# A change to a kernel

A Trainium2 kernel in raw Bass. Each change is traced through the code before it is run; then its result is given, and at the end why.

## The inputs

The reference program's inputs, by name, type and shape:

~~~text
x: float32 [2, 2048, 512]
ctx_768: float32 [2, 128, 384]
g_xattn: float32 [2]
g_ffn: float32 [2]
L0_xattn_Wq: float32 [512, 512]
L0_xattn_bq: float32 [512]
L0_xattn_Wkv: float32 [1024, 384]
L0_xattn_bkv: float32 [1024]
L0_xattn_Wo: float32 [512, 512]
L0_xattn_bo: float32 [512]
L0_ffn_w_router: float32 [512]
L0_ffn_W_qkv: float32 [1536, 512]
L0_ffn_W_out: float32 [512, 512]
L0_ffn_g1: float32 [512]
L0_ffn_g2: float32 [512]
L0_ffn_W1: float32 [1365, 512]
L0_ffn_W2: float32 [1365, 512]
L0_ffn_W3: float32 [512, 1365]
L1_xattn_Wq: float32 [512, 1024]
L1_xattn_Wk: float32 [384, 1024]
L1_xattn_Wv: float32 [384, 1024]
L1_xattn_Wo: float32 [1024, 512]
L1_xattn_bo: float32 [512]
L1_ffn_w1: float32 [2048, 512]
L1_ffn_conv_w: float32 [2048, 1, 3]
L1_ffn_conv_b: float32 [2048]
L1_ffn_w2: float32 [512, 2048]
~~~

## The kernel

This version passes the check below. Parts that the changes do not touch are left out, as marked.

~~~python
from contextlib import ExitStack, contextmanager
import numpy as np
import concourse.bass as bass
from concourse import mybir
ALU = mybir.AluOpType
ACT = mybir.ActivationFunctionType
AX = mybir.AxisListType
F32 = mybir.dt.float32
F32R = mybir.dt.float32r
BF16 = mybir.dt.bfloat16
I8 = mybir.dt.int8
I32 = mybir.dt.int32
P = 128
NB = 2
S = 2048
D = 512
KD = D // P
# ... lines 18 to 21 left out
TILE = 512
SUB = TILE // P
LAPS = S // TILE
STEPS = NB * LAPS
# ... lines 26 to 33 left out
MC = DH2 // P
BN = 6
LN_EPS = 1e-5
# ... lines 37 to 40 left out
def stage_semaphores(nc, prefix):
    handles = []
    def sem(name):
        handles.append(nc.alloc_semaphore(name=prefix + name))
        return handles[-1]
    yield sem
    nc.clear_and_free_semaphores(handles)
    nc.all_engine_barrier()
def need(eng, sem, value):
    if not (isinstance(value, int) and value <= 0):
        eng.wait_ge(sem, value)
# ... lines 52 to 54 left out
def run_steps(eng, step, ahead, front=1):
# ... lines 56 to 69 left out
def tile_view(x):
    return x.rearrange("(b n c p) d -> b n p c d", b=NB, c=SUB, p=P)
def constants(nc, ctx, io):
    c = {}
    def sb(name, shape, dt):
        c[name] = ctx.enter_context(nc.sbuf_tensor(name, shape, dt))
        return c[name]
    ident, identb = sb("ident", [P, P], F32), sb("identb", [P, P], BF16)
    ones = sb("ones", [P, P], F32)
    pick = sb("pick", [P, HG, P], BF16)
    half = sb("minus_half", [P, SUB], F32)
    graw, gates = sb("gates_raw", [P, 4], F32), sb("gates", [P, 4], F32)
    made, loaded = ctx.enter_context(nc.semaphore("const_made")), ctx.enter_context(nc.semaphore("gates_loaded"))
# ... lines 83 to 110 left out
def context_tensors(nc, ctx, L):
    sb = lambda n, s, d: ctx.enter_context(nc.sbuf_tensor(L["name"] + n, s, d))
    kh, kl = (sb(n, [P, L["inner"] // P, NB, CTX], F32R) for n in ("k_high", "k_low"))
    return kh, kl, sb("V", [P, NB, L["inner"]], F32)
class ContextStage:
    def __init__(self, nc, ctx, sem, io, L, kept_tensors, banks, side=None):
        sb = lambda n, s: ctx.enter_context(nc.sbuf_tensor(L["name"] + n, s, F32, side=side))
        inner, MT = L["inner"], L["inner"] // P
        self.io, self.L, self.banks = io, L, banks
        self.kh, self.kl, self.V = kept_tensors
        self.cT, self.wk, self.wv = sb("ctxT", [P, KC, NB * CTX]), sb("wk", [P, KC, inner]), sb("wv", [P, KC, inner])
        self.kT = sb("kT", [P, MT, NB, CTX])
        if L["bias"]:
            self.bk, self.bv = sb("bk", [P, MT]), sb("bv", [P, inner])
        self.loaded, self.made, self.kept_k, self.kept_v, self.high, self.low = (
            sem("kv_" + n) for n in ("loaded", "made", "kept_k", "kept_v", "high", "low"))
        self.MT, self.NV = MT, NB * (inner // TILE)
        self.n_loads = 5 if L["bias"] else 3
    def load(self, sp):
        rows = lambda x: x.rearrange("(k p) n -> p k n", p=P)
        io, L = self.io, self.L
# ... lines 132 to 173 left out
    def keep_v(self, act, parts=None):
# ... lines 175 to 185 left out
    sb = lambda n, s, d=F32: ctx.enter_context(nc.sbuf_tensor("S_" + n, s, d, side="right"))
# ... lines 187 to 193 left out
def narrow_attention(nc, io, cst, L, chosen):
    dh, inner = L["dh"], L["inner"]
    QT = inner // P
    name = L["name"]
    scale = float(dh) ** -0.5
    tg = cst["gates"][:, L["gate"]:L["gate"] + 1]
    tgf = cst["gates"][:, 2:3]
    CHUNKS = NB * NC
    SLOTS = GROUPS * STEPS
    with stage_semaphores(nc, name) as sem, ExitStack() as ctx, ExitStack() as main:
        sb = lambda n, s, d=F32: main.enter_context(nc.sbuf_tensor(name + n, s, d))
        keep = lambda n, s, d=F32: ctx.enter_context(nc.sbuf_tensor(name + n, s, d, side="right"))
        wo, wr = keep("wo", [P, QT, D]), keep("w_router", [P, D])
        R, N2 = ([keep(f"{n}{i}", [P, SUB, D]) for i in range(2)] for n in ("res", "xn2_"))
        oT_last = keep("oT1", [P, QT, TILE])
        junk = keep("junk", [P, D])
# ... lines 210 to 219 left out
        kh, kl, V = context_tensors(nc, main, L)
        wqh, wql = sb("wq_high", [P, KD, inner], F32R), sb("wq_low", [P, KD, inner], F32R)
        bq, bo = sb("bq", [P, QT]), sb("bo", [P, D])
        X = sb("x", [P, SUB, D])
# ... lines 224 to 226 left out
        oT = [sb("oT0", [P, QT, TILE]), oT_last]
        wq = oT_last[:, :, :].rearrange("p q n -> p (q n)").rearrange("p (k n) -> p k n", k=KD)
        pr = sb("probs", [P, HG, TILE])
        rz = sb("rz", [P, TILE])
        stats, mv = sb("stats", [P, SUB, BN]), sb("mv", [P, SUB, 2])
        var, rstd = sb("var", [P, SUB]), sb("rstd", [P, SUB])
# ... lines 233 to 236 left out
        SC = ctx.enter_context(nc.psum_tensor(name + "SC", [P, HG, TILE], F32))
        with ExitStack() as early:
            stage = ContextStage(nc, early, sem, io, L, (kh, kl, V), [SC[:, i, :] for i in range(HG)], side="right")
# ... lines 240 to 242 left out
        PJ = ctx.enter_context(nc.psum_tensor(name + "PJ", [P, TILE], F32))
        TX = ctx.enter_context(nc.psum_tensor(name + "TX", [P, KD, P], F32))
        OB = ctx.enter_context(nc.psum_tensor(name + "OB", [P, TILE], F32))
        ZB = ctx.enter_context(nc.psum_tensor(name + "ZB", [P, TILE], F32))
# ... lines 247 to 255 left out
        stored = [sem(f"stored{i}") for i in range(2)]
# ... lines 257 to 265 left out
        w_mm, fin, biased = sem("out_made"), sem("x_added"), sem("res_biased")
# ... lines 267 to 272 left out
        part, ranked, hots, found, id_kept, id_ok = (sem(n) for n in (
            "rank_parts", "ranked", "hot_ready", "tokens_found", "tokens_kept", "idx_ready"))
# ... lines 275 to 294 left out
        def store(sp, n):
            par = n % 2
            sp.wait_ge(p_xn, SUB * (n + 1))
            sp.dma_start(xn_dr[n // LAPS, n % LAPS], N2[par][:, :, :]).then_inc(stored[par], 16)
            sp.wait_ge(p_done, SUB * (n + 1))
            sp.dma_start(out_dr[n // LAPS, n % LAPS], R[par][:, :, :]).then_inc(stored[par], 16)
# ... lines 301 to 305 left out
            pool.tensor_tensor(rstd2[:, one_col], var2[:, one_col], cst["minus_half"][:, 0:1], ALU.pow).then_inc(p_rs, 1)
# ... lines 307 to 370 left out
        def project_out(pe, n, c, part, parts):
            if part == 0:
                pe.wait_ge(o_ok, QT * (n + 1))
            for k in range(part * QT // parts, (part + 1) * QT // parts):
                mm = pe.matmul(out_bank(n, c), oT[n % 2][:, k, c * P:(c + 1) * P], wo[:, k, :],
                               start=k == 0, stop=k == QT - 1)
            if part == parts - 1:
                mm.then_inc(w_mm, 1)
# ... lines 379 to 509 left out
                pool.tensor_tensor(rstd[:, :], var[:, :], cst["minus_half"][:, :], ALU.pow).then_inc(ln_rs, 1)
# ... lines 511 to 544 left out
            def keep_xT(n, c):
                act.wait_ge(x_tr, SUB * n + c + 1)
                need(act, x_lo, SUB * n + c - 1)
                act.activation(xt[c % 2][:, :, :], TX[:, :, :], ACT.Copy).then_inc(x_te, 1)
                act.wait_ge(x_te, SUB * n + c + 1)
                if c == 0:
                    need(act, q_mm, QT * n)
                act.activation(xh[:, :, c * P:(c + 1) * P], xt[c % 2][:, :, :], ACT.Copy).then_inc(x_hi, 1)
# ... lines 553 to 786 left out
        def finish(stage, prefetch):
            tiles = {SLOTS + 4: range(0, 3), SLOTS + 5: range(3, 4), SLOTS + 6: range(4, 6), SLOTS + 7: range(6, 9),
                     SLOTS + 8: range(9, stage.MT + stage.NV)}
            with nc.Block() as block:
# ... lines 791 to 835 left out
                def _(dve):
                    for s in range(SLOTS, VIRTUAL):
                        add_out(dve, s)
                        score(dve, s)
                        compare(dve, s)
                        choose(dve, s)
# ... lines 842 to 848 stand in the diff
    HT = P // dh
# ... lines 850 to 873 stand in the diff
        stats, mv = sb("stats", [P, SUB, BN]), sb("mv", [P, SUB, 2])
        var, rstd = sb("var", [P, SUB]), sb("rstd", [P, SUB])
        mx = sb("mx", [P, SUB, HG])
# ... lines 877 to 906 stand in the diff
        sp_passed, dve_passed = sem("sp_passed"), sem("dve_passed")
        x_in, r_in = sem("x_in"), [sem(f"r_in{i}") for i in range(2)]
        wq_hi, wq_lo = sem("wq_high"), sem("wq_low")
        stored = [sem(f"stored{i}") for i in range(2)]
        wo_sc, wo_hi, wo_lo, bo_ok, m2z = (sem(n) for n in ("wo_scaled", "wo_high", "wo_low", "bo_scaled", "m2_zeroed"))
# ... lines 912 to 918 left out
        o_ok, o_hi, o_lo = sem("o_divided"), sem("oT_high"), sem("oT_low")
        z_ln, z_ex, z_t = sem("z_ln"), sem("rz_guess"), sem("z_times_guess")
        w_mm, fin, biased = sem("out_made"), sem("x_added"), sem("res_biased")
# ... lines 922 to 941 left out
        def unit(n, half, c):
            return UNITS * n + SUB * half + c
        block = ctx.enter_context(nc.Block())
        @block.sync
        def _(sp):
# ... lines 947 to 971 left out
            def store(lap, par):
                n = 2 * lap + par
                wait_apart(sp, p_done, SUB * (n + 1), sp_passed)
                sp.dma_start(out_dr[par, lap], R[par][:, :, :]).then_inc(stored[par], 16)
                if post == "route":
                    sp.dma_start(tile_view(io["xn2_d"])[par, lap], N2[par][:, :, :]).then_inc(stored[par], 16)
                    sp.dma_start(io["scores_d"].rearrange("(b n c p) -> b n p c", b=NB, c=SUB, p=P)[par, lap],
                                 rt[par][:, :], allow_slow_non_contiguous=True).then_inc(stored[par], 16)
                else:
                    sp.dma_start(padded_tile_view(io["xq_d"])[par, lap], N2[par][:, :, :]).then_inc(stored[par], 16)
                    sp.dma_start(io["rs_d"][:, 1:S + 1].rearrange("b (n c p) -> b n p c", c=SUB, p=P)[par, lap],
                                 rt[par][:, :], allow_slow_non_contiguous=True).then_inc(stored[par], 16)
            def step(lap, par):
                n = 2 * lap + par
                wait_apart(sp, stored[par], 48 * (lap + 1), sp_passed)
                sp.dma_start(R[par][:, :, :], x_dr[par, lap]).then_inc(r_in[par], 16)
                if not is_last(lap, par, 2):
                    wait_apart(sp, x_tr, SUB * (n + 2), sp_passed)
                    load_x(lap + 1, par)
# ... lines 991 to 999 stand in the diff
            if post == "quantise":
                pool.memset(zb, 0.0).then_inc(zeroed, 1)
                pool.memset(zf, 0.0).then_inc(zeroed, 1)
            def ln_rstd(n):
                pool.wait_ge(ln_var, n + 1)
                pool.tensor_tensor(rstd[:, :], var[:, :], cst["minus_half"][:, :], ALU.pow).then_inc(ln_rs, 1)
# ... lines 1006 to 1013 left out
            def post_rstd(n, c):
                pool.wait_ge(p_var, SUB * n + c + 1)
                pool.tensor_tensor(rstd2[:, c:c + 1], var2[:, c:c + 1], cst["minus_half"][:, 0:1], ALU.pow)\
                    .then_inc(p_rs, 1)
# ... lines 1018 to 1024 left out
            if stage:
                stage.low_k(pool)
            ln_rstd(1)
            pool.wait_ge(b_in, 48 if post == "route" else 32)
            pool.tensor_scalar(bo[:, :], bo[:, :], tg, None, ALU.mult).then_inc(bo_ok, 1)
            pool.wait_ge(bo_ok, 1)
# ... lines 1031 to 1037 stand in the diff
                for j in range(GROUPS):
                    turn_x = j == 1 and not last
# ... lines 1040 to 1058 left out
                    if not first:
                        for back, half, c, bank in out_units(lap, par, j):
# ... lines 1061 to 1068 stand in the diff
                act.wait_ge(x_tr, SUB * n + c + 1)
                need(act, x_lo, SUB * n + c - 1)
                act.activation(xt[c % 2][:, :, :], TX[:, :, :], ACT.Copy).then_inc(x_te, 1)
                act.wait_ge(x_te, SUB * n + c + 1)
                if c == 0:
                    need(act, q_mm, QT * n)
                act.activation(xh[:, :, c * P:(c + 1) * P], xt[c % 2][:, :, :], ACT.Copy).then_inc(x_hi, 1)
# ... lines 1076 to 1084 left out
            def guess_rz(n, j):
# ... lines 1086 to 1090 left out
                act.activation(rz[:, :], rz[:, :], ACT.Exp, scale=-1.0).then_inc(z_ex, 1)
            def split_wo(part):
                act.wait_ge(b_in, 48 if post == "route" else 32)
                for k in range(part * QT // 2, (part + 1) * QT // 2):
# ... lines 1095 to 1101 stand in the diff
                act.activation(oh[i][:, m, :], of[:, :] if QG == 1 else OB[:, :], ACT.Copy).then_inc(o_hi, 1)
            act.preload_act_table_set("natural_log_exp_and_others")
            for c in range(SUB):
                keep_xT(0, c)
# ... lines 1106 to 1156 left out
        def _(pe):
# ... lines 1158 to 1166 left out
            def project_q(n, m, bank=PJ, banks=1):
                pe.wait_ge(x_hi, SUB * (n + 1))
                pe.wait_ge(x_lo, SUB * (n + 1))
                need(pe, q_ev, QT * n + m + 1 - banks)
                for k in range(KD):
                    for w, x in ((wqh, xh), (wql, xh), (wqh, xl)):
# ... lines 1173 to 1182 stand in the diff
            def scores_for_max(n, par, j):
                pe.wait_ge(q_ev, QT * n + QG * (j + 1))
                for t in range(QG):
                    i = QG * j + t
                    for c in range(SUB):
                        toks = slice(c * P, (c + 1) * P)
# ... lines 1189 to 1218 left out
            def step(lap, par):
# ... lines 1220 to 1222 left out
                for j in range(GROUPS):
# ... lines 1224 to 1262 left out
                    more = j < GROUPS - 1 or not last
                    if more and (QG > 1 or first):
                        turn_maxima(GROUPS * n + j + 1)
# ... lines 1266 to 1272 stand in the diff
                                pe.wait_ge(z_r, GROUPS * n + j + 1)
# ... lines 1274 to 1277 left out
                        elif c == 2:
                            pe.wait_ge(x_te, SUB * STEPS if last else SUB * (n + 2))
# ... lines 1280 to 1293 stand in the diff
                        transpose_x(n + 1, 2)
                        transpose_x(n + 1, 3)
                    elif turn_x and QG == 1:
                        transpose_x(n + 1, 3)
# ... lines 1298 to 1308 stand in the diff
                dve.wait_ge(x_in, 16 * (n + 1))
                for c in range(SUB):
                    dve.bn_stats(stats[:, c, :], X[:, c, :]).then_inc(ln_st, 1)
# ... lines 1312 to 1321 left out
            def add_out(n, par, half, c, bank):
                u = unit(n, half, c)
                dve.wait_ge(w_mm, u + 1)
                if half == 0:
                    dve.wait_ge(biased, SUB * n + c + 1)
                else:
                    dve.wait_ge(fin, u + 1 - SUB)
                dve.tensor_tensor(R[par][:, c, :], bank, R[par][:, c, :], ALU.add).then_inc(fin, 1)
            def measure(n, par, c):
                dve.wait_ge(fin, unit(n, QG - 1, c) + 1)
                dve.bn_stats(st2[:, c, :], R[par][:, c, :]).then_inc(p_st, 1)
                wait_apart(dve, p_st, SUB * n + c + 1, dve_passed)
                dve.bn_aggr(mv2[:, c, :], st2[:, c, :]).then_inc(p_mv, 1)
                dve.wait_ge(p_mv, SUB * n + c + 1)
                dve.tensor_scalar(var2[:, c:c + 1], mv2[:, c, 1:2], LN_EPS, None, ALU.add).then_inc(p_var, 1)
# ... lines 1337 to 1420 left out
            def step(lap, par):
# ... lines 1422 to 1425 left out
                for j in range(GROUPS):
# ... lines 1427 to 1451 left out
                    if QG == 1 and not first and j:
                        finish(*back1, j - 1)
# ... lines 1454 to 1456 left out
                        low_o(n, j, 1)
# ... lines 1458 to 1467 stand in the diff
              x="x1_d", out="x3_d", post="quantise")
# ... lines 1469 to 1488 left out
WH = WP // 2
WW = DH2 * D // P // WH
def weight_buffers(nc, ctx, sem, mean):
    sb = lambda n, s, d=F32: ctx.enter_context(nc.sbuf_tensor("W_" + n, s, d))
    return {"raw": [sb(f"raw{i}", [P, WW]) for i in range(2)], "whole": [sb(f"whole{i}", [P, WW], BF16) for i in range(2)],
            "tot": sb("tot", [P, WP]), "sums": sb("sums", [P, 2]), "inv": sb("inv", [P, 2]), "mean": mean,
            "magic": sb("magic", [P, 1]),
            "loaded": [sem(f"w_loaded{i}") for i in range(2)], "stored": [sem(f"w_stored{i}") for i in range(2)],
            **{n: sem("w_" + n) for n in ("summed", "spread", "folded", "means", "inverse", "rounded", "capped",
                                          "ready", "magic_ok")}}
# ... lines 1499 to 1501 left out
        parts = DH2 // WW
# ... lines 1503 to 1518 left out
    dve.tensor_scalar(wb["mean"][:, :], wb["sums"][:, :], 1.0 / (DH2 * D), 1e-5, ALU.mult, ALU.max)\
# ... lines 1520 to 1527 left out
    raw = wb["raw"][i % 2][:, :]
# ... lines 1529 to 1538 left out
def choice_layer(nc, io, cst, context, mean, chosen, narrow, finish, banks):
    NS = NB * HALVES
    HD = D // H
    QT = D // P
    scale = float(HD) ** -0.5
    tgf = cst["gates"][:, 2:3]
    with stage_semaphores(nc, "C_") as sem, ExitStack() as ctx:
        sb = lambda n, s, d=F32: ctx.enter_context(nc.sbuf_tensor("C_" + n, s, d))
# ... lines 1547 to 1564 left out
        ss, rs = sb("ss", [P, NS]), sb("rs", [P, NS])
        PS = ctx.enter_context(nc.psum_tensor("C_PS", [P, 8, TILE], F32))
# ... lines 1567 to 1580 left out
            pool.tensor_tensor(rs[:, :], ss[:, :], cst["minus_half"][:, 0:NS], ALU.pow).then_inc(sc, 1)
# ... lines 1582 to 1587 left out
        stat, ve, sc, out, turned, kept = (sem("1" + n) for n in ("stat", "var", "rstd", "normed", "turned", "hT"))
        made, ev, q_low, kz_zero = sem("qkv_made"), sem("qkv_kept"), sem("q_low"), sem("kz_zeroed")
# ... lines 1590 to 1593 left out
        kT, V = kv[:, 0:QT, :], kv[:, QT:2 * QT, :]
# ... lines 1595 to 1643 left out
        oT = hT
# ... lines 1645 to 1649 left out
        OB, ZB, MB = PS[:, 4, 0:CAP], PS[:, 4, CAP:2 * CAP], 5
# ... lines 1651 to 1766 left out
        made, added, based = sem("o_made"), sem("o_added"), sem("o_based")
        stat, ve, sc, out, turned, kept = (sem("3" + n) for n in ("stat", "var", "rstd", "normed", "turned", "hT"))
# ... lines 1769 to 1870 left out
def shape_constants():
    i = np.arange(P)
    tok = np.zeros((P, NB * S // P, 2), np.float32)
    tok[:, :, 0], tok[:, :, 1] = np.arange(NB * S // P)[None, :], i[:, None]
# ... lines 1875 to 1877 left out
    return {"c_following": (i[None, :] >= i[:, None]).astype(np.float32), "c_tok": tok, "c_masks": masks,
# ... lines 1879 to 1885 stand in the diff
        MP, NBUF, LAG, FOLD = MC // 2, 4, 2, 4
        w1q, w2q = sb("w1q", [P, KD, DH2], BF16), sb("w2q", [P, MC, D], BF16)
        cw, cb = sb("cw", [P, MC, 3]), sb("cb", [P, MC])
        XQ = [sb(f"xq{i}", [P, SUB, D], BF16) for i in range(2)]
        XT = [sb(f"xT{i}", [P, KD, TILE], BF16) for i in range(2)]
        RS = [sb(f"rs{i}", [P, TILE]) for i in range(2)]
        R = [sb(f"res{i}", [P, SUB, D]) for i in range(2)]
        HQ, XH = sb("hq", [2 * STEPS, D], BF16), sb("xh", [P, KD, 2 * STEPS], BF16)
# ... lines 1894 to 1900 stand in the diff
        mg = sb("mean_gate", [P, 1])
        f2 = [sb(f"f2_{i}", [P, SUB]) for i in range(2)]
        pb = lambda n, s, d=F32: ctx.enter_context(nc.psum_tensor("E_" + n, s, d))
        HP, YT = pb("HP", [P, 2, 2, TILE]), pb("YT", [P, SUB, 2, P])
        SBK, OP = pb("SB", [P, TILE]), pb("OP", [P, TILE])
        TX = SBK[:, :].bitcast(BF16).rearrange("p (k n) -> p k n", n=TILE)
# ... lines 1907 to 1912 stand in the diff
        x_tr, x_te = sem("x_transposed"), sem("xT_ready")
        h_mm, h_s, h_halo = sem("h_made"), sem("h_scaled"), sem("h_edges")
        tl, ce, co, t0, t2, sil = (sem(n) for n in ("tap_left", "centre_even", "centre_odd", "taps_added", "tap_right", "silu"))
        y_tr, amk, a2_ok, un_ok, ru_ok, f_ok = (sem(n) for n in (
            "y_turned", "amax_pair", "token_max", "unit_ok", "ru_ok", "f_ok"))
        sp_mm, q8, qb, o_mm, o_ok = sem("ru_spread"), sem("y_int8"), sem("y_bf16"), sem("out_made"), sem("out_added")
        QUANT, CAST, OUT, ADD = (4, 5, 6, 7), (5, 6, 7, 0), (7, 1, 3, 5), (6, 0, 2, 4)
        r_dr, out_dr = tile_view(io["x3_d"]), tile_view(io["out"])
        xq_dr = padded_tile_view(io["xq_d"])
        left = io["xq_d"][:, 0:S, :].rearrange("b (n r) d -> b n r d", r=TILE)[:, :, 0, :]
        right = io["xq_d"][:, 2:S + 2, :].rearrange("b (n r) d -> b n r d", r=TILE)[:, :, TILE - 1, :]
# ... lines 1924 to 1928 left out
        def _(sp):
            def load_rows(n):
                sp.dma_start(XQ[n % 2][:, :, :], xq_dr[n % 2, n // 2]).then_inc(xq_in[n % 2], 16)
            def load_units(n):
                sp.dma_start(RS[n % 2][:, :], rs_c[n % 2, n // 2].to_broadcast([P, TILE])).then_inc(rs_in[n % 2], 16)
            def store(n):
                if n < STEPS - 1:
                    sp.wait_ge(o_ok, SUB * (n + 1))
                    sp.dma_start(out_dr[n % 2, n // 2], R[n % 2][:, :, :]).then_inc(stored[n % 2], 16)
                else:
# ... lines 1939 to 1955 stand in the diff
            for n in range(2, STEPS + 1):
                if n < STEPS:
                    sp.wait_ge(x_tr, 2 * (n - 1))
                    load_rows(n)
                    sp.wait_ge(h_s, MP * (n - 1))
# ... lines 1961 to 1971 left out
        def _(pe):
            identb, ident = cst["identb"], cst["ident"]
            def turn(n, half):
                need(pe, x_te, 2 * n + half)
                need(pe, q8, SUB * (n - 2))
                pe.wait_ge(xq_in[n % 2], 16 * (n // 2 + 1))
                for i, k in enumerate((2 * half, 2 * half + 1)):
                    for c in range(SUB):
                        mm = pe.transpose(TX[:, i, c * P:(c + 1) * P], XQ[n % 2][:, c, k * P:(k + 1) * P], identb[:, :])
                mm.then_inc(x_tr, 1)
# ... lines 1982 to 1988 left out
            def project_in(n, p):
# ... lines 1990 to 1993 left out
                for e in range(2):
                    m = 2 * p + e
                    for k in range(KD):
                        mm = pe.matmul(HP[:, i % 2, e, :], w1q[:, k, m * P:(m + 1) * P], XT[n % 2][:, k, :],
# ... lines 1998 to 2003 stand in the diff
                    mm = pe.matmul(OP[:, :], yb[:, k, c * P:(c + 1) * P], w2q[:, k, :], start=k == 0, stop=k == MC - 1)
                mm.then_inc(o_mm, 1)
# ... lines 2006 to 2012 left out
            def spread(n):
                pe.wait_ge(ru_ok, n + 1)
                pe.wait_ge(x_te, 2 * min(n + 3, STEPS))
                need(pe, q8, SUB * n)
# ... lines 2017 to 2040 stand in the diff
                    if 1 <= n <= STEPS and p == FOLD + 1:
                        spread(n - 1)
                    if p in OUT:
                        done = n - 1 if p == MP - 1 else n - 2
# ... lines 2045 to 2047 left out
        def _(pool):
            def halo(n, p):
                i, t = MP * n + p, n % 2 * LAPS + n // 2
# ... lines 2051 to 2056 stand in the diff
            halo(0, 0)
            for n in range(STEPS):
                for p in range(MP):
                    i = MP * n + p
# ... lines 2061 to 2072 left out
        def _(act):
            def keep_xT(n, half):
                act.wait_ge(x_tr, 2 * n + half + 1)
                act.activation(XT[n % 2][:, 2 * half:2 * half + 2, :], TX[:, :, :], ACT.Copy).then_inc(x_te, 1)
            def to_bf16(n, c):
                act.wait_ge(q8, SUB * n + c + 1)
                need(act, o_mm, SUB * (n - 1) + c + 1)
                toks = slice(c * P, (c + 1) * P)
                act.activation(yb[:, :, toks], y8[:, :, toks], ACT.Copy).then_inc(qb, 1)
            def products(n, p):
# ... lines 2083 to 2085 left out
                act.activation(U[i % 2][:, 1, :], hs[i % NBUF][:, 1, 1:TILE + 1], ACT.Copy,
                               scale=cw[:, 2 * p + 1, 1:2]).then_inc(co, 1)
# ... lines 2088 to 2093 stand in the diff
                act.activation(Y[n % 2][:, m, :], hs[i % NBUF][:, 1, 0:TILE], ACT.Identity,
                               bias=cb[:, m:m + 1], scale=cw[:, m, 0:1]).then_inc(tl, 1)
            def unit_out(n):
                act.wait_ge(un_ok, n + 1)
                need(act, o_ok, SUB * (n - 1))
                act.activation(f2[n % 2][:, :], un[:, :], ACT.Copy, scale=mg[:, :]).then_inc(f_ok, 1)
            def silu(i):
# ... lines 2101 to 2111 stand in the diff
                for p in range(MP):
                    i = MP * n + p
# ... lines 2114 to 2126 left out
        def _(dve):
            def scale(n, p):
                i = MP * n + p
                dve.wait_ge(h_mm, i + 1)
                if p == 0:
                    dve.wait_ge(rs_in[n % 2], 16 * (n // 2 + 1))
                need(dve, t2, 2 * (i - NBUF + 1))
                dve.tensor_tensor(hs[i % NBUF][:, :, 1:TILE + 1], HP[:, i % 2, :, :],
                                  RS[n % 2][:, :].rearrange("p (a t) -> p a t", a=1).to_broadcast([P, 2, TILE]),
                                  ALU.mult).then_inc(h_s, 1)
# ... lines 2137 to 2159 left out
            def quantise(n, c):
                dve.wait_ge(sp_mm, n + 1)
                need(dve, qb, SUB * (n - 1) + c + 1)
                toks = slice(c * P, (c + 1) * P)
                dve.tensor_tensor(y8[:, :, toks], Y[n % 2][:, :, toks],
                                  SBK[:, toks].rearrange("p (a t) -> p a t", a=1).to_broadcast([P, MC, P]),
                                  ALU.mult).then_inc(q8, 1)
            def add_out(n, c):
                dve.wait_ge(o_mm, SUB * n + c + 1)
                dve.wait_ge(r_in[n % 2], 16 * (n // 2 + 1))
                dve.wait_ge(f_ok, n + 1)
                dve.scalar_tensor_tensor(out=R[n % 2][:, c, :], in0=OP[:, :], scalar=f2[n % 2][:, c:c + 1],
                                         in1=R[n % 2][:, c, :], op0=ALU.mult, op1=ALU.add).then_inc(o_ok, 1)
# ... lines 2173 to 2178 stand in the diff
            dve.tensor_tensor(hh[:, :, :], hb, rsh[:, :].rearrange("p (a t) -> p a t", a=1)
                              .to_broadcast([P, MC, 2 * STEPS]), ALU.mult).then_inc(hh_ok, 1)
            for n in range(STEPS + 2):
                for p in range(MP):
# ... lines 2183 to 2194 left out
                    if p in ADD:
                        done = n - 1 if p == ADD[0] else n - 2
                        if 0 <= done < STEPS:
                            add_out(done, ADD.index(p))
_OUT_SHAPE = (NB, S, D)
def program(nc, io):
# ... lines 2201 to 2215 stand in the diff
    nc = _bacc.Bacc("TRN2", target_bir_lowering=False, num_devices=1)
# ... lines 2217 to 2229 left out
~~~

## The check

Each version is built for the chip and then run in the instruction-level simulator with its race detector on. The run must end, and the outputs must be finite and agree with the reference within bounds. A version can fail by a data race, a semaphore race, a deadlock, NaN or inf, wrong values, a read of memory that it has not written, or a refusal by the build. The simulator fills memory that was never written with NaN and refuses most reads of bytes that still belong to an earlier tile. The race detector takes semaphore waits and drains, with what follows from them, as order. Queue order serves between TensorE's matmuls and transposes, except in the row-tile case below; on another engine it does not order a compute instruction's write after an earlier compute instruction's read, whatever the distance. It also counts as data races, when nothing orders them, two engines on one PSUM bank and 32-partition quadrant, reads included; two matmuls from different row tiles of one tiling mode into one bank and quadrant; and two Pool instructions in which different Q7 cores both read or both write the same 16 partitions, the cores being counted from each operand's start partition. A wait on an engine's compute instruction covers its earlier compute instructions. Most reads of SBUF or PSUM bytes last written under another tensor's name are refused, padding included.

## Change 1, to the kernel above

~~~diff
--- before.py
+++ after.py
@@ -842,7 +842,8 @@
                     stage.low_k(dve)
         spare_banks = [SC[:, HG - 1, :], TXF, PJ[:, :]]
         yield finish, spare_banks
-def wide_attention(nc, io, cst, L, context=None):
+@contextmanager
+def wide_attention(nc, io, cst, L, context):
     dh, inner = L["dh"], L["inner"]
     QT = inner // P
     QG = QT // GROUPS
@@ -850,24 +851,26 @@
     name = L["name"]
     scale = float(dh) ** -0.5
     tg = cst["gates"][:, L["gate"]:L["gate"] + 1]
-    with stage_semaphores(nc, name) as sem, ExitStack() as ctx:
+    with stage_semaphores(nc, name) as sem, ExitStack() as kept, ExitStack() as ctx:
         sb = lambda n, s, d=F32: ctx.enter_context(nc.sbuf_tensor(name + n, s, d))
-        kh, kl, V = context or context_tensors(nc, ctx, L)
+        keep = lambda n, s, d=F32: kept.enter_context(nc.sbuf_tensor(name + n, s, d, side="right"))
+        kh, kl, V = context
         RING, OT = 2 * QG, QT // QG
         wqh, wql = sb("wq_high", [P, KD, inner], F32R), sb("wq_low", [P, KD, inner], F32R)
-        woh, wol = sb("wo_high", [P, QT, D], F32R), sb("wo_low", [P, QT, D], F32R)
+        woh, wol = ([make(f"wo_{part}{i}", [P, OT, D], F32R) for i, make in enumerate((sb, keep))] for part in ("high", "low"))
         bq, bo = sb("bq", [P, QT]), sb("bo", [P, D])
         X = sb("x", [P, SUB, D])
-        R = [sb(f"res{i}", [P, SUB, D]) for i in range(2)]
+        R = [make(f"res{i}", [P, SUB, D]) for i, make in enumerate((sb, keep))]
         xt = [sb(f"xT{i}", [P, KD, P]) for i in range(2)]
         xh, xl = sb("xT_high", [P, KD, TILE], F32R), sb("xT_low", [P, KD, TILE], F32R)
         qh, ql = sb("q_high", [P, RING, TILE], F32R), sb("q_low", [P, RING, TILE], F32R)
+        N2 = [make(f"xq_{i}", [P, SUB, D], BF16) for i, make in enumerate((sb, keep))]
+        rt = [make(f"rs{i}", [P, SUB]) for i, make in enumerate((sb, keep))]
         with ExitStack() as raw:
-            sr = lambda n, s: raw.enter_context(nc.sbuf_tensor(name + n, s, F32))
-            wq, wo = sr("wq_raw", [P, 2 * OT * TILE]), sr("wo_raw", [P, QT, D])
-            wq = wq[:, 0:KD * inner].rearrange("p (k n) -> p k n", k=KD)
-        oT = sb("oT", [P, 2, 2, OT, TILE], F32R)
-        oh, ol = [oT[:, i, 0, :, :] for i in range(2)], [oT[:, i, 1, :, :] for i in range(2)]
+            wq = raw.enter_context(nc.sbuf_tensor(name + "wq_raw", [P, KD, inner], F32))[:, :, :]
+            wo = raw.enter_context(nc.sbuf_tensor(name + "wo_raw", [P, QT, D], F32, side="right"))
+        oT = [make(f"oT{i}", [P, 2, OT, TILE], F32R) for i, make in enumerate((sb, keep))]
+        oh, ol = [oT[i][:, 0, :, :] for i in range(2)], [oT[i][:, 1, :, :] for i in range(2)]
         of = sb("o", [P, TILE]) if QG == 1 else None
         pr = sb("probs", [P, HG, TILE])
         rz = sb("rz", [P, TILE])
@@ -877,30 +880,20 @@
         m2 = sb("m2", [P, SUB, P], BF16)
         mT = sb("mT", [P, TILE], BF16)
         post = L["post"]
-        if post == "route":
-            wr = sb("w_router", [P, D])
-            N2 = [sb(f"xn2_{i}", [P, SUB, D]) for i in range(2)]
-            rt = [sb(f"router{i}", [P, SUB]) for i in range(2)]
-            junk = sb("junk", [P, D])
-            tgf = cst["gates"][:, 2:3]
-        else:
-            N2 = [sb(f"xq_{i}", [P, SUB, D], BF16) for i in range(2)]
-            N8, xn = sb("xq8", [P, D], I8), sb("xn2", [P, D])
-            am = sb("amax", [P, SUB])
-            ra = sb("ramax", [P, SUB])
-            rt = [sb(f"rs{i}", [P, SUB]) for i in range(2)]
-            zb, zf = N2[1][0:1, 0, :], rt[1][0:1, 0:1]
-            zeroed, edges = sem("zeroed"), sem("edges")
+        N8, xn = sb("xq8", [P, D], I8), sb("xn2", [P, D])
+        am = sb("amax", [P, SUB])
+        ra = sb("ramax", [P, SUB])
+        zb, zf = N2[1][0:1, 0, :], rt[1][0:1, 0:1]
+        zeroed, edges = sem("zeroed"), sem("edges")
         st2, mv2 = sb("stats2", [P, SUB, BN]), sb("mv2", [P, SUB, 2])
         var2, rstd2 = sb("var2", [P, SUB]), sb("rstd2", [P, SUB])
         SC = ctx.enter_context(nc.psum_tensor(name + "SC", [P, HG, TILE], F32))
         PJ = ctx.enter_context(nc.psum_tensor(name + "PJ", [P, TILE], F32))
-        stage = None if context else ContextStage(nc, ctx, sem, io, L, (kh, kl, V), SC)
+        stage = None
         TX = ctx.enter_context(nc.psum_tensor(name + "TX", [P, KD, P], F32))
         OB = ctx.enter_context(nc.psum_tensor(name + "OB", [P, TILE], F32))
         ZB = ctx.enter_context(nc.psum_tensor(name + "ZB", [P, TILE], F32))
         first_banks = (PJ, OB, ZB)
-        last_banks = (ZB[:, :], PJ[:, :])
         TXF = TX[:, :, :].rearrange("p k n -> p (k n)")
         mps = SC[:, HG - 1, 0:TILE // 2].bitcast(BF16)
         w_in, b_in = sem("w_in"), sem("b_in")
@@ -991,9 +984,7 @@
                 if not (isinstance(lap, int) and n == 0):
                     store(lap - 1 + par, par ^ 1)
             run_steps(sp, step, 2)
-            store(LAPS - 1, 1)
-            for par in range(2):
-                sp.wait_ge(stored[par], 48 * (LAPS + 1))
+            sp.wait_ge(stored[0], 48 * (LAPS + 1))
         @block.gpsimd
         def _(pool):
             pool.memset(m2[:, :, :], 0.0).then_inc(m2z, 1)
@@ -1031,7 +1022,7 @@
             def low_wo(part):
                 for k in range(part * QT // 2, (part + 1) * QT // 2):
                     pool.wait_ge(wo_hi, k + 1)
-                    pool.tensor_tensor(wol[:, k, :], wo[:, k, :], woh[:, k, :].bitcast(F32), ALU.subtract).then_inc(wo_lo, 1)
+                    pool.tensor_tensor(wol[part][:, k % OT, :], wo[:, k, :], woh[part][:, k % OT, :].bitcast(F32), ALU.subtract).then_inc(wo_lo, 1)
             def step(lap, par):
                 n = 2 * lap + par
                 first, last = isinstance(lap, int) and n == 0, is_last(lap, par, 1)
@@ -1061,8 +1052,6 @@
                             if half == QG - 1:
                                 post_rstd(n + back, c)
             run_steps(pool, step, 2, front=2)
-            for c in range(SUB):
-                post_rstd(STEPS - 1, c)
         @block.scalar
         def _(act):
             def keep_xT(n, c):
@@ -1095,7 +1084,7 @@
                     act.activation(wo[:, k, :], wo[:, k, :], ACT.Copy, scale=tg).then_inc(wo_sc, 1)
                 for k in range(part * QT // 2, (part + 1) * QT // 2):
                     act.wait_ge(wo_sc, k + 1)
-                    act.activation(woh[:, k, :], wo[:, k, :], ACT.Copy).then_inc(wo_hi, 1)
+                    act.activation(woh[part][:, k % OT, :], wo[:, k, :], ACT.Copy).then_inc(wo_hi, 1)
             def high_o(n, par, j, t):
                 i, m = par if QG == 1 else j // 2, (QG * j + t) % OT
                 act.wait_ge(o_ok, QT * n + QG * j + t + 1)
@@ -1173,10 +1162,10 @@
                         mm = pe.matmul(bank[:, :], w[:, k, m * P:(m + 1) * P], x[:, k, :],
                                        start=k == 0 and x is xh and w is wqh, stop=k == KD - 1 and x is xl)
                 mm.then_inc(q_mm, 1)
-            def project_out(i, k0, c, bank, part, parts):
+            def project_out(i, half, c, bank, part, parts):
                 for k in range(part * OT // parts, (part + 1) * OT // parts):
                     for o, w in ((oh, woh), (oh, wol), (ol, woh)):
-                        mm = pe.matmul(bank, o[i][:, k, c * P:(c + 1) * P], w[:, k0 + k, :],
+                        mm = pe.matmul(bank, o[i][:, k, c * P:(c + 1) * P], w[half][:, k, :],
                                        start=k == 0 and o is oh and w is woh, stop=k == OT - 1 and o is ol)
                 if part == parts - 1:
                     mm.then_inc(w_mm, 1)
@@ -1266,7 +1255,7 @@
                     for u, (back, half, c, bank) in enumerate(units):
                         if first and j == 2 and u == 0 or not first and j == 0 and u == 0:
                             pe.wait_ge(wo_lo, QT)
-                        i, k0 = (par ^ 1, 0) if QG == 1 else (half, OT * half)
+                        i = par ^ 1 if QG == 1 else half
                         pe.wait_ge(o_lo, QT * (n + back) + OT * (half + 1))
                         if QG > 1:
                             if u == 0:
@@ -1280,14 +1269,14 @@
                         else:
                             pe.wait_ge(fin, unit(n - 1, 0, c))
                         if QG == 1:
-                            project_out(i, k0, c, bank, 0, 2)
+                            project_out(i, half, c, bank, 0, 2)
                             if turn_x:
                                 transpose_x(n + 1, 2)
                             if more:
                                 turn_maxima(GROUPS * n + j + 1)
-                            project_out(i, k0, c, bank, 1, 2)
+                            project_out(i, half, c, bank, 1, 2)
                         else:
-                            project_out(i, k0, c, bank, 0, 1)
+                            project_out(i, half, c, bank, 0, 1)
                             if turn_x:
                                 transpose_x(n + 1, 2 + u)
                     if turn_x and not units:
@@ -1298,11 +1287,6 @@
                     if QG > 1:
                         weigh(n, par, j, 1)
             run_steps(pe, step, 2, front=2)
-            pe.wait_ge(o_lo, QT * STEPS)
-            for c in range(SUB):
-                u = unit(STEPS - 1, QG - 1, c)
-                pe.wait_ge(fin, u if c == 0 else max(u - 1, unit(STEPS - 1, QG - 1, 0)))
-                project_out(1, OT * (QG - 1), c, last_banks[c % 2], 0, 1)
         @block.vector
         def _(dve):
             def ln_stats(n, lap, par):
@@ -1458,10 +1442,72 @@
                 if not first and QG == 1:
                     finish(*back1, SUB - 1)
             run_steps(dve, step, 2, front=2)
-            for c in range(SUB):
-                add_out(STEPS - 1, 1, QG - 1, c, last_banks[c % 2])
-                measure(STEPS - 1, 1, c)
-                finish(STEPS - 1, LAPS - 1, 1, c)
+        ctx.close()
+        yield LastTile(io, kept, (oh[1], ol[1]), (woh[1], wol[1]), R[1], N2[1], rt[1])
+class LastTile:
+    def __init__(self, io, kept, o, wo, res, xq, rs):
+        self.io, self.kept, self.o, self.wo, self.res, self.xq, self.rs = io, kept, o, wo, res, xq, rs
+    def prepare(self, sb, sem, half, banks):
+        self.half, self.banks = half, banks
+        self.xn, self.x8 = [sb(f"last_xn{i}", [P, D], F32) for i in range(2)], [sb(f"last_x8_{i}", [P, D], I8) for i in range(2)]
+        self.stats, self.mv = sb("last_stats", [P, SUB, BN], F32), sb("last_mv", [P, SUB, 2], F32)
+        self.var, self.rstd, self.am, self.inv = (sb("last_" + n, [P, SUB], F32) for n in ("var", "rstd", "amax", "inverse"))
+        self.made, self.added, self.measured, self.folded, self.var_ok, self.rstd_ok, self.normed, self.amax_ok = (
+            sem("last_" + n) for n in ("made", "added", "measured", "folded", "var", "rstd", "normed", "amax"))
+        self.unit_ok, self.inv_ok, self.int8, self.done, self.first_stored, self.stored = (
+            sem("last_" + n) for n in ("unit", "inverse", "int8", "done", "first_stored", "stored"))
+    def project(self, pe, c):
+        (oh, ol), (wh, wl) = self.o, self.wo
+        toks = slice(c * P, (c + 1) * P)
+        K = oh.shape[1]
+        for k in range(K):
+            for o, w in ((oh, wh), (oh, wl), (ol, wh)):
+                mm = pe.matmul(self.banks[c], o[:, k, toks], w[:, k, :], start=k == 0 and o is oh and w is wh,
+                               stop=k == K - 1 and o is ol)
+        mm.then_inc(self.made, 1)
+    def add_rows(self, dve, c):
+        dve.wait_ge(self.made, c + 1)
+        dve.tensor_tensor(self.res[:, c, :], self.banks[c], self.res[:, c, :], ALU.add).then_inc(self.added, 1)
+        dve.wait_ge(self.added, c + 1)
+        dve.bn_stats(self.stats[:, c, :], self.res[:, c, :]).then_inc(self.measured, 1)
+        dve.wait_ge(self.measured, c + 1)
+        dve.bn_aggr(self.mv[:, c, :], self.stats[:, c, :]).then_inc(self.folded, 1)
+        dve.wait_ge(self.folded, c + 1)
+        dve.tensor_scalar(self.var[:, c:c + 1], self.mv[:, c, 1:2], LN_EPS, None, ALU.add).then_inc(self.var_ok, 1)
+    def scale(self, pool, c):
+        pool.wait_ge(self.var_ok, c + 1)
+        pool.tensor_tensor(self.rstd[:, c:c + 1], self.var[:, c:c + 1], self.half, ALU.pow).then_inc(self.rstd_ok, 1)
+    def quantise(self, dve, c):
+        xn, unit, inv = self.xn[c % 2], self.rs[:, c:c + 1], self.inv[:, c:c + 1]
+        dve.wait_ge(self.rstd_ok, c + 1)
+        dve.tensor_scalar(xn[:, :], self.res[:, c, :], self.mv[:, c, 0:1], self.rstd[:, c:c + 1], ALU.subtract, ALU.mult)\
+           .then_inc(self.normed, 1)
+        dve.wait_ge(self.normed, c + 1)
+        dve.tensor_reduce(self.am[:, c:c + 1], xn[:, :], AX.X, ALU.max, apply_absolute_value=True).then_inc(self.amax_ok, 1)
+        dve.wait_ge(self.amax_ok, c + 1)
+        dve.tensor_scalar(unit, self.am[:, c:c + 1], 1e-5, 1.0 / 127, ALU.max, ALU.mult).then_inc(self.unit_ok, 1)
+        dve.wait_ge(self.unit_ok, c + 1)
+        dve.reciprocal(inv, unit).then_inc(self.inv_ok, 1)
+        dve.wait_ge(self.inv_ok, c + 1)
+        need(dve, self.done, c - 1)
+        dve.tensor_scalar(self.x8[c % 2][:, :], xn[:, :], inv, None, ALU.mult).then_inc(self.int8, 1)
+    def cast(self, act, c):
+        act.wait_ge(self.int8, c + 1)
+        act.activation(self.xq[:, c, :], self.x8[c % 2][:, :], ACT.Copy).then_inc(self.done, 1)
+    def store_first(self, sp):
+        sp.wait_ge(self.done, 1)
+        sp.dma_start(padded_tile_view(self.io["xq_d"])[NB - 1, LAPS - 1, :, 0], self.xq[:, 0, :]).then_inc(self.first_stored, 16)
+        sp.dma_start(self.unit_rows()[:, 0:1], self.rs[:, 0:1], allow_slow_non_contiguous=True).then_inc(self.first_stored, 16)
+    def unit_rows(self):
+        return self.io["rs_d"][:, 1:S + 1].rearrange("b (n c p) -> b n p c", c=SUB, p=P)[NB - 1, LAPS - 1]
+    def store_rest(self, sp):
+        sp.wait_ge(self.done, SUB)
+        sp.dma_start(tile_view(self.io["x3_d"])[NB - 1, LAPS - 1], self.res[:, :, :]).then_inc(self.stored, 16)
+        sp.dma_start(padded_tile_view(self.io["xq_d"])[NB - 1, LAPS - 1, :, 1:SUB], self.xq[:, 1:SUB, :]).then_inc(self.stored, 16)
+        sp.dma_start(self.unit_rows()[:, 1:SUB], self.rs[:, 1:SUB], allow_slow_non_contiguous=True).then_inc(self.stored, 16)
+        sp.wait_ge(self.stored, 48)
+    def wait_stored(self, eng):
+        eng.wait_ge(self.stored, 48)
 LAYER0 = dict(name="A_", dh=32, inner=512, bias=True, gate=0, wk="WkT0", wv="WvT0", wq="WqT0", wo="WoT0", bo="bo0",
               x="x", out="x1_d", post="route")
 LAYER1 = dict(name="D_", dh=64, inner=1024, bias=False, gate=1, wk="Wk1", wv="Wv1", wq="Wq1", wo="Wo1", bo="bo1",
@@ -1879,7 +1925,7 @@
             "c_places": np.arange(CAP, dtype=np.float32)[None, :]}
 def padded_tile_view(x):
     return x[:, 1:S + 1, :].rearrange("b (n c p) d -> b n p c d", c=SUB, p=P)
-def ternary_layer(nc, io, cst, mean):
+def ternary_layer(nc, io, cst, mean, last):
     tg = cst["gates"][:, 3:4]
     with stage_semaphores(nc, "E_") as sem, ExitStack() as ctx:
         sb = lambda n, s, d=F32: ctx.enter_context(nc.sbuf_tensor("E_" + n, s, d))
@@ -1894,7 +1940,7 @@
         rsq, rsh, hh = sb("rs_q", [2 * STEPS, 1]), sb("rs_halo", [P, 2 * STEPS]), sb("hh", [P, MC, 2 * STEPS])
         hs = [sb(f"hs{i}", [P, 2, TILE + 2]) for i in range(NBUF)]
         U = [sb(f"centre{i}", [P, 2, TILE]) for i in range(2)]
-        Y = [sb(f"y{i}", [P, MC, TILE]) for i in range(2)]
+        Y = [sb("y0", [P, MC, TILE])]
         y8, yb = sb("y8", [P, MC, TILE], I8), sb("yb", [P, MC, TILE], BF16)
         am = sb("am", [P, SUB, MP])
         a2, un, ru = sb("a2", [P, SUB]), sb("unit", [P, SUB]), sb("ru", [P, SUB])
@@ -1907,6 +1953,10 @@
         hb = YT[:, 0:2, :, :].rearrange("p c e x -> p (c e x)")[:, 0:MC * 2 * STEPS].rearrange("p (m t) -> p m t", t=2 * STEPS)
         ht = YT[:, 2, 0, 0:KD * STEPS].bitcast(BF16).rearrange("p (k t) -> p k t", t=2 * STEPS)
         hr = YT[:, 3, 0, 0:2 * STEPS]
+        last_banks = [OP[:, :], *(YT[:, i:i + 2, :, :].rearrange("p c e x -> p (c e x)") for i in (0, 2)), HP[:, 1, 1, :]]
+        last.prepare(sb, sem, cst["minus_half"][:, 0:1], last_banks)
+        last.kept.close()
+        Y.append(ctx.enter_context(nc.sbuf_tensor("E_y1", [P, MC, TILE], F32, side="right")))
         w1_in, w2_in, conv_in, cw_ok = sem("w1_in"), sem("w2_in"), sem("conv_in"), sem("taps_scaled")
         xq_in, rs_in, r_in, stored = ([sem(f"{n}{i}") for i in range(2)] for n in ("xq_in", "rs_in", "r_in", "stored"))
         hq_in, h_tr, xh_ok, hb_mm, hh_ok = sem("hq_in"), sem("h_turned"), sem("xh_ready"), sem("halo_made"), sem("halo_kept")
@@ -1939,17 +1989,23 @@
                     for c in range(SUB):
                         sp.wait_ge(o_ok, SUB * n + c + 1)
                         sp.dma_start(out_dr[n % 2, n // 2, :, c], R[n % 2][:, c, :]).then_inc(stored[n % 2], 16)
+            def load_edges(b, at, x, r):
+                sp.dma_start(HQ[at:at + LAPS, :], x[b]).then_inc(hq_in, 16)
+                sp.dma_start(rsq[at:at + LAPS, :], r[b], allow_slow_non_contiguous=True).then_inc(hq_in, 16)
             load_rows(0)
-            for b in range(NB):
-                for at, x, r in ((b * LAPS, left, rs_l), (STEPS + b * LAPS, right, rs_r)):
-                    sp.dma_start(HQ[at:at + LAPS, :], x[b]).then_inc(hq_in, 16)
-                    sp.dma_start(rsq[at:at + LAPS, :], r[b], allow_slow_non_contiguous=True).then_inc(hq_in, 16)
-            load_units(0)
             sp.dma_start(w1q[:, :, :], io["w1b_d"].rearrange("p (k n) -> p k n", k=KD)).then_inc(w1_in, 16)
             sp.dma_start(cw[:, :, :], io["conv_w"]).then_inc(conv_in, 16)
             sp.dma_start(cb[:, :], io["conv_b"]).then_inc(conv_in, 16)
+            load_units(0)
+            load_edges(0, 0, left, rs_l)
+            load_edges(0, STEPS, right, rs_r)
+            load_edges(1, LAPS, left, rs_l)
+            last.store_first(sp)
+            sp.wait_ge(last.first_stored, 32)
+            load_edges(1, STEPS + LAPS, right, rs_r)
             load_rows(1)
             load_units(1)
+            last.store_rest(sp)
             sp.dma_start(w2q[:, :, :], io["w2b_d"].rearrange("p (k n) -> p k n", k=MC)).then_inc(w2_in, 16)
             for n in range(2):
                 sp.dma_start(R[n][:, :, :], r_dr[n, 0]).then_inc(r_in[n], 16)
@@ -1998,6 +2054,7 @@
                                        start=k == 0, stop=k == KD - 1)
                 mm.then_inc(h_mm, 1)
             def project_out(n, c):
+                pe.wait_ge(w2_in, 16)
                 pe.wait_ge(qb, SUB * n + c + 1)
                 need(pe, o_ok, SUB * n + c)
                 for k in range(MC):
@@ -2017,24 +2074,30 @@
                 for c in range(SUB):
                     mm = pe.transpose(SBK[:, c * P:(c + 1) * P], ru[:, c:c + 1].to_broadcast([P, P]), ident[:, :])
                 mm.then_inc(sp_mm, 1)
-            for half in range(2):
-                turn(0, half)
-            pe.wait_ge(hq_in, 16 * 4 * NB)
-            for k in range(KD):
-                mm = pe.transpose(ht[:, k, :], HQ[:, k * P:(k + 1) * P], identb[0:2 * STEPS, 0:2 * STEPS])
-            pe.transpose(hr, rsq[:, 0:1].to_broadcast([2 * STEPS, P]), ident[0:2 * STEPS, 0:2 * STEPS]).then_inc(h_tr, 1)
+            def turn_edges():
+                pe.wait_ge(last.added, SUB)
+                pe.wait_ge(hq_in, 16 * 4 * NB)
+                for k in range(KD):
+                    pe.transpose(ht[:, k, :], HQ[:, k * P:(k + 1) * P], identb[0:2 * STEPS, 0:2 * STEPS])
+                pe.transpose(hr, rsq[:, 0:1].to_broadcast([2 * STEPS, P]), ident[0:2 * STEPS, 0:2 * STEPS]).then_inc(h_tr, 1)
+            for c in range(SUB):
+                last.project(pe, c)
+                if c in (1, 2):
+                    turn(0, c - 1)
             pe.wait_ge(w1_in, 16)
             for n in range(STEPS + 2):
                 for p in range(MP):
                     i = MP * n + p
                     if 0 <= i - FOLD - 1 < MP * STEPS:
                         turn_y(i - FOLD - 1)
+                    if i == 1:
+                        pe.wait_ge(last.added, SUB)
                     if n < STEPS:
                         project_in(n, p)
-                    if i == 0:
+                    if i == 1:
+                        turn_edges()
                         edges()
-                        pe.wait_ge(w2_in, 16)
-                    if i == 1:
+                    if i == FOLD:
                         pe.wait_ge(hh_ok, 1)
                     if n + 1 < STEPS and p in (1, 2):
                         turn(n + 1, p - 1)
@@ -2051,6 +2114,8 @@
                 need(pool, t2, 2 * (i - NBUF + 1))
                 pool.tensor_tensor(hs[i % NBUF][:, :, 0:TILE + 2:TILE + 1], hh[:, 2 * p:2 * p + 2, t:2 * STEPS:STEPS],
                                    cst["ones"][:, 0:4].rearrange("p (a t) -> p a t", a=2), ALU.mult).then_inc(h_halo, 1)
+            for c in range(SUB):
+                last.scale(pool, c)
             pool.wait_ge(cw_ok, 1)
             pool.wait_ge(conv_in, 32)
             pool.wait_ge(hh_ok, 1)
@@ -2088,6 +2153,8 @@
                 act.wait_ge(h_halo, i + 1)
                 if p == 0:
                     need(act, q8, SUB * (n - 1))
+                if i == MP:
+                    last.wait_stored(act)
                 act.activation(Y[n % 2][:, 2 * p, :], hs[i % NBUF][:, 0, 0:TILE], ACT.Copy,
                                scale=cw[:, 2 * p, 0:1]).then_inc(tl, 1)
                 m = 2 * p + 1
@@ -2101,11 +2168,15 @@
                 act.wait_ge(t2, 2 * i + 2)
                 y = Y[i // MP % 2][:, 2 * (i % MP):2 * (i % MP) + 2, :]
                 act.activation(y, y, ACT.Silu).then_inc(sil, 1)
-            for half in range(2):
-                keep_xT(0, half)
+            keep_xT(0, 0)
+            last.cast(act, 0)
+            keep_xT(0, 1)
+            last.cast(act, 1)
             act.wait_ge(h_tr, 1)
             act.activation(XH[:, :, :], ht, ACT.Copy).then_inc(xh_ok, 1)
             act.activation(rsh[:, :], hr, ACT.Copy).then_inc(xh_ok, 1)
+            for c in (2, 3):
+                last.cast(act, c)
             act.wait_ge(cw_ok, 2)
             act.wait_ge(conv_in, 32)
             for n in range(STEPS + 2):
@@ -2173,6 +2244,14 @@
             dve.wait_ge(conv_in, 32)
             dve.tensor_scalar(cw[:, :, :], cw[:, :, :], mean[:, 0:1], None, ALU.mult).then_inc(cw_ok, 1)
             dve.tensor_scalar(mg[:, :], mean[:, 1:2], tg, None, ALU.mult).then_inc(cw_ok, 1)
+            last.add_rows(dve, 0)
+            last.quantise(dve, 0)
+            last.add_rows(dve, 1)
+            last.add_rows(dve, 2)
+            last.quantise(dve, 1)
+            last.add_rows(dve, 3)
+            last.quantise(dve, 2)
+            last.quantise(dve, 3)
             dve.wait_ge(cw_ok, 1)
             dve.wait_ge(hb_mm, 1)
             dve.wait_ge(xh_ok, 2)
@@ -2201,15 +2280,16 @@
     with ExitStack() as ctx:
         cst = constants(nc, ctx, io)
         mean = ctx.enter_context(nc.sbuf_tensor("w_mean", [P, 2], F32))
-        right, narrow = ExitStack(), ExitStack()
+        right, narrow, wide = ExitStack(), ExitStack(), ExitStack()
         chosen = chosen_tensors(nc, right)
         finish, banks = narrow.enter_context(narrow_attention(nc, io, cst, LAYER0, chosen))
         with ExitStack() as kept:
             context = context_tensors(nc, kept, LAYER1)
             choice_layer(nc, io, cst, context, mean, chosen, narrow, finish, banks)
             right.close()
-            wide_attention(nc, io, cst, LAYER1, context)
-        ternary_layer(nc, io, cst, mean)
+            last = wide.enter_context(wide_attention(nc, io, cst, LAYER1, context))
+        ternary_layer(nc, io, cst, mean, last)
+        wide.close()
 def kernel(**inputs):
     import concourse.bacc as _bacc
     from concourse.bass_utils import run_bass_kernel_spmd as _run
~~~

### Trace

1. Hunks in order.
 - `wide_attention` becomes a context manager with a second stack `kept`.
 - `woh`, `wol`, `R`, `N2`, `rt`, `oT` are split: index 0 left, index 1 right. `wo_raw` moves right.
 - The "route" branch of the allocations goes, as does `last_banks`; `stage` is now plain `None`.
 - The SP, Pool, PE and DVE tails for tile 7 go. SP now waits only on `stored[0]`.
 - Writes and reads of `woh`/`wol` are indexed `[part][k % OT]` and `w[half]`.
 - `ctx.close()` and a yield of `LastTile` end the function.
 - `LastTile` has new tiles and 14 semaphores. In the ternary layer its work precedes the loop, in banks OP, YT (two) and HP[1][1].
 - `y1` goes right, over the kept tensors. SP loads are reordered, and `turn_edges`, `hh_ok` and `w2_in` waits move.

2. Weight split. The passing code used `k0 = OT * half` for QG > 1. D_ has inner 1024, so QT = 8. `i = j // 2` with two oT halves fits GROUPS 4, QG 2, OT 4. Part 0 writes k 0..3 into `woh[0]`, and part 1 writes k 4..7 into `woh[1][k % 4]`. Half 1 with k 0..3 reads the old index 4 + k. The indices agree.

3. Overlays. `wq_raw` is 4*1024*4 = 16384 bytes, and left `oT0` is 2*4*512*4 = 16384. `wo_raw` is 8*512*4 = 16384, and right `oT1` is the same. Before, oT half 0 lay over wq and half 1 over wo, so each new tile covers the same raw bytes as before. The waits that guard them are unchanged.

4. Removed waits. Does anything still cover `stored[1]`? Step (3,1) on SP has `wait_apart(sp, stored[par], 48 * (lap + 1), sp_passed)` = 192, which is an initial 48 plus laps 0..2. Tile 7's store is gone, so 192 is the final value. Tile 6 is stored by `store(3, 0)` in step 7, and `stored[0]` is waited at 240. The PE tail's wait on `o_lo` 64 is replaced by the end of the Block. The narrow stage also carries work across Blocks, though the synchronisation at a Block's exit is not printed.

5. State of tile 7 at hand-over. The old tail added only half QG-1, so half 0 is already in R[1]. `oh[1]`, `ol[1]` hold half 1. `LastTile` adds exactly that, 4 chunks of 12 matmuls each. Start is on the first and stop on the last. `oh.shape[1]` is OT = 4.

6. Space in the ternary layer before `last.kept.close()`, per partition:
 - w1q 16384, w2q 16384, cw+cb 256, XQ 8192, XT 8192, RS 4096, R 16384, HQ 1024, XH 128, rsq+rsh+hh 1092, hs 16448, U 8192, y0 32768, y8 8192, yb 16384, small 212: 154328 bytes.
 - The last tile's: xn 4096, x8 1024, small 192: 159640.
 - Right: 8192*3 + 4096 + 16 + 16384 = 45072. Sum 204712.
 - Printed constants and mean are about 2360, so roughly 207100 against about 208 KiB. Some lines of `constants` are unseen; about 5.6 KiB is spare.
 After the close, y1 takes 32768 in place of 45072.

7. PSUM. HP 4 banks, YT 2, SBK 1, OP 1: eight. Each last bank is 512 fp32 wide; YT[0:2] and YT[2:4] are a bank each. Each chunk has its own bank. SBK is used meanwhile by `turn(0, half)`, and the second turn waits x_te 1, so ACT's read is over. At i = 0 PE writes HP[0] while DVE may read HP[1][1], a different bank. At i = 1 PE waits `last.added` 4 before HP[1], and `turn_edges` waits the same before YT. OP is next written by project_out, later still. No bank conflict.

8. The moved `hh_ok` wait. `hb` is in YT[0:2]; the first `turn_y(0)` comes at i = 5, and the wait is at i = 4. The bank is free in time. project_in at i = 2 needs DVE scaling, which needs hb_mm from `edges()` at i = 1, already issued.

9. Could the prologue deadlock?
 - PE: project 0, 1, turn(0,0), project 2, turn(0,1), project 3.
 - ACT: keep_xT 0, cast 0 (int8 1), keep_xT 1, cast 1, then h_tr.
 - DVE: add 0, quantise 0, add 1, add 2, quantise 1, add 3, quantise 2, quantise 3. Quantise 2 needs done 1 and quantise 3 done 2; both precede ACT's h_tr wait.
 - Pool: scale 0..3 follow var_ok.
 - SP: store_first needs done 1; DVE's conv_in loads were issued before it.
 - PE's hq_in 128 needs first_stored 32, then the fourth edge load. xq_in[1] for turn(1,0) comes after that. Every chain moves.

10. Same-engine hazards on DVE. Quantise 2 rewrites xn[0], which int8(0) read. Its own `done` wait comes only later, before int8. Between them add_rows(1) waits on `added` 2, a DVE instruction issued after int8(0), and that covers it. For xn[1], add_rows(3) does it. x8[0] is read by ACT; done ≥ 1 precedes its rewrite. Each stats, aggr, var, unit, inv link has a wait, as the Trainium skill on the Vector engine demands for read-after-write.

11. DRAM. The last tile is batch 1, tokens 1536..2047, padded rows 1537..2048. left[1] reads rows 0, 512, 1024, 1536, none of them written by it. right[1] reads 513, 1025, 1537, 2049; row 1537 is chunk 0, partition 0, written by store_first and waited at 32. store_rest writes rows 1665 up, disjoint from those single rows. The same holds for rs_d. x3_d and later xq loads follow `sp.wait_ge(self.stored, 48)`. load_rows(1) is batch 1, lap 0. hq_in totals 8*16 = 128.

12. y1 over kept bytes. Its first write is `products` at i = MP = 8 on ACT, preceded by `last.wait_stored(act)`. Stored 48 follows done 4, hence int8 4, made 4 and all PE reads of o and wo. The first_stored DMAs were waited on SP before the rest were issued. DVE writes to Y come after tl. The kept tensors are read under the names that wrote them, and E_ left tiles were placed while they were live.

13. Semaphores. Partial waits on DMA counts are absent: 32 and 48 are full totals. `w2_in` is now waited in project_out before any w2q read. D_ semaphores stay live through E_; the total is not printed. D_ is cleared after E_ ends with its barrier.

14. Weighing. No fault was found. The riskiest access is y1's first write over kept bytes, closed by `last.wait_stored(act)`. Residual risks are the SBUF margin and semaphore count. The forecast is a pass.

Verdict before the run: it passes the check (chance of passing: 80 in 100).

### Result

The version passed the check.

## Why change 1 passed

A near version failed with a data race:

~~~text
RaceCondition: Single-core race (core 0)
WRITE(D_mx) without proper synchronization with prior op WRITE(D_wo_raw) that updates D_b_in to 16, but this WRITE only waited on D_b_in >= 0 since its last clear or decrement (12 increments before that are not counted). The prior op is SDMA packets on HWDGE queue of SP (qSPDynamicHW) engines 0,1,2,3,4,5,6,7,8,9,10,11,12,13,14,15 (#110 on engine 0).
Prior Instruction I-7962 :  SP DMACopy out=[dt.float32@D_wo_raw_set:[[4096, 128], [512, 8], [1, 512]]] in=[dt.float32@in_Wo1_set:[[512, 128], [65536, 8], [1, 512]]] queue=qSPDynamicHW mode=Copy oob_is_err=True cce_op=AluOpType.bypass single_packet=False ant_dge_precooked=True  update:S[D_b_in]+=16
[cut]
~~~

From that version to this one (the hunks that bear on the fault; 3 others are left out):

~~~diff
--- before.py
+++ after.py
@@ -865,8 +865,9 @@
         xh, xl = sb("xT_high", [P, KD, TILE], F32R), sb("xT_low", [P, KD, TILE], F32R)
         qh, ql = sb("q_high", [P, RING, TILE], F32R), sb("q_low", [P, RING, TILE], F32R)
+        N2 = [make(f"xq_{i}", [P, SUB, D], BF16) for i, make in enumerate((sb, keep))]
+        rt = [make(f"rs{i}", [P, SUB]) for i, make in enumerate((sb, keep))]
         with ExitStack() as raw:
-            sr = lambda n, s: raw.enter_context(nc.sbuf_tensor(name + n, s, F32))
-            wq, wo = sr("wq_raw", [P, 2 * OT * TILE]), sr("wo_raw", [P, QT, D])
-            wq = wq[:, 0:KD * inner].rearrange("p (k n) -> p k n", k=KD)
+            wq = raw.enter_context(nc.sbuf_tensor(name + "wq_raw", [P, KD, inner], F32))[:, :, :]
+            wo = raw.enter_context(nc.sbuf_tensor(name + "wo_raw", [P, QT, D], F32, side="right"))
         oT = [make(f"oT{i}", [P, 2, OT, TILE], F32R) for i, make in enumerate((sb, keep))]
         oh, ol = [oT[i][:, 0, :, :] for i in range(2)], [oT[i][:, 1, :, :] for i in range(2)]
~~~

The easiest place to break was the placement of `wo_raw`. It is now allocated with `side="right"` while `raw` is open. It takes 8*512*4 = 16384 bytes. Once `raw` closes, the right member of `oT = [make(f"oT{i}", ...)]`, 2*4*512*4 = 16384 bytes, takes exactly its place, and left `oT0` takes that of `wq_raw`. That is the pairing of the old joint `oT`.

In the near version both raw tensors lay left while `oT1` had already gone right. Left `oT0` covered only `wq_raw`, so `pr`, `rz`, `stats`, `mv`, `var`, `rstd` and `mx` slid onto the bytes of `wo_raw`. Up to `mx` that is 8192+2048+96+32+16+16 = 10400 bytes, inside 16384. The message names this pair: the write to `D_mx` against the SP DMA into `D_wo_raw`, with `D_b_in` waited only at >= 0.

The rule comes from the message and the DMA skill page: a wait for the full completion increment orders a later write after a DMA's write. By the message, the write to `D_mx` had no such wait on `D_b_in`. In the kernel before the change, `mx` lay beyond the 32768-byte `oT`, off the raw bytes. Moving `N2` and `rt` ahead of `raw` is probably incidental (not run separately).

On a chip. No chip run of this version is shown, and a pass in the simulator leaves that open.

The trace in hindsight. The forecast was right. Step 3 decided it: "Before, oT half 0 lay over wq and half 1 over wo, so each new tile covers the same raw bytes as before". The near run confirms that this pairing matters, though the step did not say which left tiles would otherwise slide underneath. The sums 154328, 159640, 45072 and 204712 recount, as do `stored` 192 and 240. Step 3's waits on the raw bytes, step 6's sum of the constants, step 12's order of DVE after `tl` and step 13's semaphore total rested on left-out lines, and step 4's Block exit on synchronisation that is not printed. The pass settles the space and semaphore doubts for the build, and the ordering doubts for the simulator only.

To carry over. When a tensor laid over temporary raw buffers is split between the two sides of SBUF, add up which later tiles land on each raw buffer's bytes, and check that each of those tiles' first writers is ordered after the load into them and after every later read and write of the raw buffer.
